# A change to a kernel

A Trainium2 kernel in raw Bass. Each change is traced through the code before it is run; then its result is given, and at the end why.

## The inputs

From the reference program:

~~~python
kernel_name = 'mk_decoder_preln_d1_seqx_r4_104d21'
~~~

The reference program's inputs, by name, type and shape:

~~~text
x: float32 [8, 512, 256]
ctx_1024: float32 [8, 512, 256]
mask_BxSxS2_ik1: int32 [8, 512, 512]
L0_attn_ln_g: float32 [256]
L0_attn_ln_b: float32 [256]
L0_attn_w_qkvb: float32 [256, 1024]
L0_attn_b_qkvb: float32 [1024]
L0_attn_w_out: float32 [256, 256]
L0_attn_b_out: float32 [256]
L0_xattn_gamma: float32 [256]
L0_xattn_beta: float32 [256]
L0_ffn_ln_g: float32 [256]
L0_ffn_ln_b: float32 [256]
L0_ffn_w1: float32 [1024, 256]
L0_ffn_w2: float32 [256, 1024]
~~~

## The kernel

This version passes the check below. Parts that the changes do not touch are left out, as marked.

~~~python
import math
from contextlib import ExitStack
import numpy as np
import concourse.bass as bass
from concourse import mybir
F32 = mybir.dt.float32
BF16 = mybir.dt.bfloat16
I32 = mybir.dt.int32
ALU = mybir.AluOpType
ACT = mybir.ActivationFunctionType
AX = mybir.AxisListType
P = 128
B, S, D = 8, 512, 256
NH, HD = 16, 16
NW = S // P
NT = B * NW
DC = D // P
FF = 1024
FC = FF // P
CT = 16
NCK = S // CT
CW = NH * CT
CONSTS = 16
SEED = float(0x5F3759DF)
# ... lines 25 to 37 left out
ORDER = [(0, 0), (0, 1), (0, 2), (1, 0), (1, 1), (1, 2), (0, 3), (1, 3)] + [(b, w) for b in range(2, B) for w in range(NW)]
# ... lines 39 to 62 left out
class Chain:
    def __init__(self, engine, sem):
        self.engine, self.sem, self.k = engine, sem, 0
    def issue(self, instruction):
        self.k += 1
        instruction.then_inc(self.sem, 1)
        return self.k
    def need(self, place):
        self.engine.wait_ge(self.sem, place)
    def __call__(self, instruction):
        self.need(self.issue(instruction))
    def restart(self):
        self.engine.sem_clear(self.sem)
        self.k = 0
def decoder(nc, x, ctx, mask, ln_g, ln_b, w_qkvb, b_qkvb, w_out, b_out, x_gamma, x_beta,
# ... lines 78 to 83 left out
    with ExitStack() as stack:
        def sb(name, shape, dt=F32):
            return stack.enter_context(nc.sbuf_tensor(name, shape, dt))
        def sem(name):
            return stack.enter_context(nc.semaphore(name))
# ... lines 89 to 119 left out
        def take(n):
            at[0] += n
            assert at[0] <= ARENA
            return arena[:, at[0] - n:at[0]]
        y = arena[:, ARENA - NT * D:ARENA].rearrange("p (n d) -> p n d", n=NT)
        xc = y
# ... lines 126 to 131 left out
        sq = take(CW)
        betas_at = at[0]
        beta = [take(CW) for _ in range(4)]
        attn = [take(NH * P) for _ in range(2)]
        PR = take(1920)
        third = at[0]
        G1, G2, G3, G4 = take(1024), take(512), take(512), take(128)
        prod = take(1024)
        red = take(128)
        assert at[0] - third >= NW * (D + S)
        sexp_flat, kexp_flat, wq_flat = take(NH * P), take(NH // 2 * P), take(DC * 4 * D)
        sexp = sexp_flat.rearrange("p (h n) -> p h n", h=NH)
        kexp = kexp_flat.rearrange("p (b n) -> p b n", b=NH // 2)
# ... lines 145 to 150 stand in the diff
            ctx_s.append(arena[:, c0:c0 + NW * D].rearrange("p (k n) -> p k n", k=NW))
            mask_s.append(arena[:, m0:m0 + NW * S].bitcast(I32).rearrange("p (w n) -> p w n", w=NW))
        ctxT = [wq_flat[:, k * DC * S:(k + 1) * DC * S].rearrange("p (c n) -> p c n", c=DC) for k in range(2)]
        logit = [PR[:, k * S:(k + 1) * S] for k in range(2)]
        nmax, psumr, rsum = ([PR[:, 2 * S + 4 * e + k:2 * S + 4 * e + k + 1] for k in range(4)] for e in range(3))
# ... lines 156 to 160 left out
        gT = take(NT * FF)
# ... lines 162 to 170 left out
        kq = [padded[:, 2 * k + 1, :] for k in range(4)]
# ... lines 172 to 174 left out
        qe = take_work(2 * CW).rearrange("p (f e t) -> p f e t", f=DC, e=2)
# ... lines 176 to 234 left out
        flag = few(2, I32)
        ps = [stack.enter_context(nc.psum_tensor(f"ps{k}", [P, 512], F32)) for k in range(4)]
        psG = stack.enter_context(nc.psum_tensor("psG", [P, 1024], F32))
        psX = stack.enter_context(nc.psum_tensor("psX", [P, 512], F32))
        psY = stack.enter_context(nc.psum_tensor("psY", [P, 512], F32))
        psT = [psG[:, 0:512], psG[:, 512:1024]]
        psO = [psX[:, 0:D], psY[:, 0:D]]
        tok_ps = [ps[3], psX, psY]
        psS, psR = ps[3], [psX, psY]
        (consts, dve, pool_own, tern_ready, tern_T, tern_out, abs_ready, abs_sum,
         stat_ready, biases_ready, factors_ready, rounded, bounded, x_sums) = [sem(n) for n in (
             "consts dve pool_own tern_ready tern_T tern_out abs_ready abs_sum "
             "stat_ready biases_ready factors_ready rounded bounded x_sums").split()]
# ... lines 248 to 256 stand in the diff
             "xn_ready xr_ready").split()]
        (s_mm, uT_mm, g1_mm, g2_mm, ret_mm, rn_T, att_mm, k_mm, q_mm, beta_mm, n_mm, o_mm, w_mm, xn_T) = [
            sem(n) for n in ("s_mm uT_mm g1_mm g2_mm ret_mm rn_T att_mm k_mm q_mm beta_mm n_mm o_mm w_mm "
                             "xn_T").split()]
        att_masked, xb_ready, seeded, half_masked, pool_chain = (sem(n) for n in "att_masked xb_ready seeded half_masked pool_chain".split())
        ctx_in = [sem(f"ctx_in{k}") for k in range(4)]
        (ctx_T, ctxT_ready, q_ready, q_T, qT_ready, logit_mm, logit_ready, prob_ready,
         prob_T, probT_ready, pv_ready, y_ready) = [sem(n) for n in (
             "ctx_T ctxT_ready q_ready q_T qT_ready logit_mm logit_ready prob_ready "
             "prob_T probT_ready pv_ready y_ready").split()]
        (hq_ready, hq_T, hqT_ready, up_mm, act_own, gabs,
         gr_ready, gc_ready, ga_ready, gd_ready, down_mm, out_ready, stored) = [sem(n) for n in (
             "hq_ready hq_T hqT_ready up_mm act_own gabs "
             "gr_ready gc_ready ga_ready gd_ready down_mm out_ready stored").split()]
        yn_ready, hr_ready, tok_mm, picked, cand_ready = [sem(n) for n in "yn_ready hr_ready tok_mm picked cand_ready".split()]
        (means_known, squares_known, q_known, yn_known, hn_known, hn_ready, xbeta_ready, y_scaled, x2_ready, h_scaled,
         h_ready, h_last, habs_ready, cand_taken) = [sem(n) for n in (
             "means_known squares_known q_known yn_known hn_known hn_ready xbeta_ready y_scaled x2_ready h_scaled "
             "h_ready h_last habs_ready cand_taken").split()]
        found = sem("found")
        part = [sem(f"part{k}") for k in range(2)]
        whole = [sem(f"whole{k}") for k in range(2)]
        slow_part = [sem(f"slow_part{k}") for k in range(2)]
        slow_whole = [sem(f"slow_whole{k}") for k in range(2)]
        slow_own = [sem(f"slow_own{k}") for k in range(2)]
        scale_ready = [sem(f"scale_ready{k}") for k in range(2)]
# ... lines 283 to 299 left out
        def load_x(engine, k, b):
            first, last = X_GROUPS[k]
            rows = x[b:b + 1, first * CT:last * CT, :].rearrange("a (n t) d -> t (a n) d", t=CT)
            engine.dma_start(xc[b * CT:(b + 1) * CT, first:last, :], rows).then_inc(x_in[k], 16)
        @block.sync
        def _(sp):
            for b in range(B // 2):
                load_x(sp, 0, b)
            for c in range(DC):
                sp.dma_start(wq_s[:, c, :], w_qkvb[c * P:(c + 1) * P, :]).then_inc(w_in, 16)
            for b in range(B):
                load_x(sp, 1, b)
            sp.dma_start(wo_s, w_out.rearrange("(c p) n -> p c n", p=P)).then_inc(wo_in, 16)
            sp.dma_start(bb_s, everywhere(b_out)).then_inc(wo_in, 16)
            for b in range(B):
                load_x(sp, 2, b)
            sp.dma_start(wraw[0], w1.rearrange("(c p) n -> p c n", p=P)).then_inc(wraw_in, 16)
            sp.dma_start(wraw[1], w2.rearrange("(c p) n -> p c n", p=P)).then_inc(wraw_in, 16)
            def context(b):
                sp.dma_start(ctx_s[b % 4], ctx_v[:, b:b + 1].rearrange("p a k d -> p (a k) d")).then_inc(ctx_in[b % 4], 16)
                sp.dma_start(mask_s[b % 4], mask_v[:, b:b + 1].rearrange("p a w t -> p (a w) t")).then_inc(ctx_in[b % 4], 16)
            for j in range(NCK):
                w, c = j // 8, j % 8
                if j == 10:
                    sp.wait_ge(tern_ready, 8)
                    for b in range(2):
                        context(b)
                if j == NCK - 2:
                    sp.wait_ge(ret_mm, NCK)
                    for t, vec in ((xg_s, x_gamma), (xb_s, x_beta), (fg_s, f_g), (fb_s, f_b)):
                        sp.dma_start(t[:, :], everywhere(vec)).then_inc(const_in, 16)
                if j == NCK - 1:
                    sp.wait_ge(u_done, NCK)
                    context(2)
                sp.wait_ge(x_done, j + 1)
                for b in range(B):
                    sp.dma_start(xs[c * CT:(c + 1) * CT, w * B + b, :], xc[b * CT:(b + 1) * CT, j, :]).then_inc(xs_in[w], 16)
            sp.wait_ge(o_mm, NCK)
            context(3)
            for b in range(4, B):
                sp.wait_ge(pv_ready, LAST[b - 4] + 1)
                context(b)
            with sp.Fori(0, NW) as w:
                with sp.Fori(0, B) as b:
                    sp.wait_ge(out_ready, w * B + b + 1 + C)
                    sp.dma_start(out_v[:, bass.ds(w, 1), bass.ds(b, 1)].rearrange("p a c d -> p (a c) d"),
                                 xs[:, bass.ds(w * B + b, 1), :]).then_inc(stored, 16)
            sp.wait_ge(stored, 16 * NT)
        @block.gpsimd
        def _(pool):
            G = nc.gpsimd
            G.memset(ident[:, :], 0.0).then_inc(pool_own, 1)
            G.memset(block16[:, :], -1.0).then_inc(pool_own, 1)
            G.memset(ones[:, :], 1.0).then_inc(consts, 1)
            pool.wait_ge(pool_own, 2)
            blocks = block16[:, :].rearrange("p (h i) -> p h i", h=NH // DC)
            G.affine_select(out=blocks, in_=blocks, compare_op=ALU.is_ge, fill=0.0, base=0,
                            pattern=[[-HD, NH // DC], [0, HD]], channel_multiplier=1).then_inc(pool_own, 1)
            pool.wait_ge(pool_own, 3)
            G.affine_select(out=blocks, in_=blocks, compare_op=ALU.is_ge, fill=0.0, base=HD - 1,
                            pattern=[[HD, NH // DC], [0, HD]], channel_multiplier=-1).then_inc(consts, 1)
# ... lines 361 to 363 left out
            G.tensor_copy(ident_b[:, :], ident[:, :]).then_inc(consts, 1)
            G.memset(cbuf, 0.0).then_inc(consts, 1)
            for k in range(5):
                G.memset(padded[:, 2 * k, :], 0.0).then_inc(consts, 1)
            G.memset(kexp.rearrange("p b n -> p (b n)"), 0.0).then_inc(consts, 1)
            G.memset(sexp.rearrange("p h n -> p (h n)"), 0.0).then_inc(consts, 1)
            G.memset(ust.rearrange("p e n -> p (e n)"), 0.0).then_inc(consts, 1)
            G.memset(G3, 0.0).then_inc(consts, 1)
            pool.wait_ge(consts, 14)
            g3 = G3.rearrange("p (q t s) -> p q t s", t=2, s=4)
            for t in range(2):
                G.memset(g3[:, :, t, 2 + t], 1.0).then_inc(consts, 1)
            def mask_attention(j):
                pool.wait_ge(att_out, 4 * (j + 1))
                keys = attn[j % 2].rearrange("p (h t) -> p h t", h=NH)
                G.affine_select(out=keys, in_=keys, compare_op=ALU.is_ge, fill=0.0, base=0,
                                pattern=[[0, NH], [1, P]], channel_multiplier=-1).then_inc(half_masked, 1)
                pool.wait_ge(half_masked, j + 1)
                pairs = attn[j % 2].rearrange("p (h b t) -> p h b t", h=NH, t=CT)
                G.affine_select(out=pairs, in_=pairs, compare_op=ALU.is_ge, fill=0.0, base=0,
                                pattern=[[0, NH], [-CT, B], [0, CT]], channel_multiplier=1).then_inc(att_masked, 1)
            own = Chain(pool, pool_chain)
            def key_norms(m):
                pool.wait_ge(seeded, m + 1)
                ss, root, sqr = nrm
                for n in range(3):
                    own(G.tensor_tensor(sqr, root, root, ALU.mult))
                    own(G.tensor_tensor(sqr, sqr, ss, ALU.mult))
                    own(G.tensor_scalar(sqr, sqr, -0.5, 1.5, ALU.mult, ALU.add))
                    if n < 2:
                        own(G.tensor_tensor(root, root, sqr, ALU.mult))
# ... lines 395 to 400 stand in the diff
                G.tensor_scalar(t, t, ROUND + 1.0, ROUND - 1.0, ALU.min, ALU.max).then_inc(bounded, 1)
            for m in range(3):
                key_norms(m)
            pool.wait_ge(wo_in, 32)
            for j in range(NCK):
                pool.wait_ge(u_done, j + 1)
                pool.wait_ge(xr_ready, j + 1)
                G.tensor_tensor(xc[:, j, :], xc[:, j, :], bb_s, ALU.add).then_inc(xb_ready, 1)
# ... lines 409 to 414 stand in the diff
            def beta_added(n):
                b, w = ORDER[n]
                i = w * B + b
                pool.wait_ge(q_ready, n + 1)
                G.tensor_tensor(xs[:, i, :], xs[:, i, :], xb_s, ALU.add).then_inc(xbeta_ready, 1)
            def attended_added(n):
# ... lines 421 to 424 left out
                G.tensor_tensor(y[:, i, :], y[:, i, :], xg_s, ALU.mult).then_inc(y_scaled, 1)
                pool.wait_ge(y_scaled, n + 1)
                G.tensor_tensor(xs[:, i, :], xs[:, i, :], y[:, i, :], ALU.add).then_inc(x2_ready, 1)
            def hidden_scaled(n):
# ... lines 429 to 431 left out
                G.tensor_tensor(t, t, fg_s, ALU.mult).then_inc(h_scaled, 1)
                pool.wait_ge(h_scaled, n + 1)
                G.tensor_tensor(t, t, fb_s, ALU.add).then_inc(h_ready, 1)
# ... lines 435 to 443 left out
                for k in HIDDEN_AT.get(n, ()):
                    if k < ON_POOL:
                        hidden_scaled(k)
# ... lines 447 to 452 stand in the diff
                    rows = slice(32 * r, 32 * r + 32)
                    for e in range(2):
                        cols = slice(32 * r + HD * e, 32 * r + HD * e + HD)
                        last = A.activation(sexp[rows, :, cols],
                                            psS[rows, :].rearrange("p (h n) -> p h n", n=32)[:, :, HD * e:HD * e + HD],
                                            ACT.Copy, scale=nparity[rows, e:e + 1])
                last.then_inc(sexp_act, 1)
            def updates_out(j):
                act.wait_ge(u_done, j + 1)
                act.wait_ge(uT_mm, j)
                A.activation(upd.rearrange("p (h t) -> p h t", t=CT),
                             cbuf.rearrange("p (h s) -> p h s", s=48)[:, :, 0:CT], ACT.Copy).then_inc(upd_out, 1)
# ... lines 465 to 471 left out
            def keys_spread(j):
                act.wait_ge(kt_ready, j + 1)
                act.wait_ge(s_mm, j)
                for r in range(4):
                    rows = slice(32 * r, 32 * r + 32)
# ... lines 477 to 479 left out
            def attention_out(j, r):
                act.wait_ge(att_mm, 4 * j + r + 1)
                if r == 0 and j >= 1:
                    act.wait_ge(o_mm, j - 1)
                A.activation(attn[j % 2][:, r * 512:(r + 1) * 512], ps[(2, 0)[r % 2]][:, :], ACT.Copy).then_inc(att_out, 1)
            def keys(m):
                act.wait_ge(k_mm, m + 1)
                act.wait_ge(n_mm, m)
                for f in range(DC):
                    A.activation(kq[m % 4][:, f * P:(f + 1) * P], ps[1][:, f * P:(f + 1) * P], ACT.Identity,
                                 bias=bcol[:, DC + f:DC + f + 1])
                    last = A.activation(sq[:, f * P:(f + 1) * P], ps[1][:, f * P:(f + 1) * P], ACT.Square,
                                        bias=bcol[:, DC + f:DC + f + 1])
                last.then_inc(kraw_ready, 1)
            def outputs_turned(j):
                act.wait_ge(o_mm, j + 1)
# ... lines 496 to 501 stand in the diff
                    last = A.activation(kq[m % 4][:, CW + f * P:CW + (f + 1) * P], ps[2][:, f * P:(f + 1) * P], ACT.Identity,
                                        bias=bcol[:, f:f + 1])
                last.then_inc(dq_ready, 1)
            def betas(m):
                act.wait_ge(beta_mm, m + 1)
                for f in range(DC):
                    last = A.activation(beta[m % 4][:, f * P:(f + 1) * P], ps[0][:, f * P:(f + 1) * P], ACT.Sigmoid,
                                        bias=bcol[:, 3 * DC + f:3 * DC + f + 1])
                last.then_inc(beta_ready, 1)
            def scaled_by_feature(m):
                act.wait_ge(xn_T, m + 1)
                for c in range(DC):
                    last = A.activation(nT[m % 4][:, c, :], ps[0][:, c * P:(c + 1) * P], ACT.Identity,
                                        bias=lnb_s[:, c:c + 1], scale=lng_s[:, c:c + 1])
                last.then_inc(nT_ready, 1)
            def queries_by_parity(j):
                act.wait_ge(att_mm, 4 * j)
# ... lines 519 to 575 left out
            def weights_turned(q):
                act.wait_ge(tern_T, q + 1)
                if q < 2:
                    A.activation(w1t[:, q, :], ps[q][:, :].bitcast(BF16), ACT.Copy).then_inc(tern_out, 1)
                else:
                    A.activation(flat(w2t[:, 4 * (q - 2):4 * (q - 2) + 4, :]), psT[q - 2].bitcast(BF16), ACT.Copy).then_inc(tern_out, 1)
            def row_sums(i):
# ... lines 583 to 586 left out
                A.activation(scrap[i % 2], xs[:, i, :], ACT.Copy, accum_out=s1[:, i:i + 1]).then_inc(act_own, 1)
            def row_means(w):
                act.wait_ge(act_own, (w + 1) * B)
                A.activation(qs[:, w * B:(w + 1) * B], s1[:, w * B:(w + 1) * B], ACT.Copy, scale=-1.0 / D).then_inc(means_known, 1)
# ... lines 591 to 618 left out
            def context_whole(b, c):
                act.wait_ge(ctx_T, DC * b + c + 1)
                A.activation(ctxT[b][:, c, :], context_bank(b, c), ACT.Copy).then_inc(ctxT_ready, 1)
            def context_piece(b, p):
# ... lines 623 to 625 left out
                A.activation(ctxT[b % 2][:, p // 2, p % 2 * D:p % 2 * D + D], piece_bank, ACT.Copy).then_inc(ctxT_ready, 1)
# ... lines 627 to 634 left out
            def query_turned(n):
# ... lines 636 to 638 left out
                A.activation(flat(nT[n % 2][:, :, :]), query_bank(n), ACT.Copy, scale=-1.0 / math.sqrt(D)).then_inc(qT_ready, 1)
# ... lines 640 to 645 left out
            def probabilities_turned(n):
# ... lines 647 to 649 left out
                A.activation(probT[n % 2], ps[prob_bank(n)][:, :], ACT.Copy).then_inc(probT_ready, 1)
# ... lines 651 to 671 left out
            def exists(i):
                return 0 <= i < NCK
# ... lines 674 to 684 left out
            scaled_by_feature(0)
            normed_x(1)
            act.wait_ge(bias_in, 128)
# ... lines 688 to 694 stand in the diff
            act.wait_ge(consts, CONSTS)
# ... lines 696 to 702 stand in the diff
                    queries_by_parity(j)
                    if j < NCK - 1:
                        keys_spread(j)
                if exists(j - 1):
                    updates_turned(j - 1)
                if j == NCK:
# ... lines 709 to 712 left out
                if exists(j):
                    attention_out(j, 0)
                    attention_out(j, 1)
                if exists(m + 2):
                    normed_x(m + 2)
                if exists(j):
# ... lines 719 to 721 left out
                if exists(j):
                    early_work(j)
                    early_stats(j)
                if exists(j - 1):
                    outputs_turned(j - 1)
                if exists(m):
# ... lines 728 to 733 stand in the diff
                    query(0)
                    query(1)
                    context_whole(0, 0)
# ... lines 737 to 764 left out
            def quantised(i):
# ... lines 766 to 768 left out
                A.activation(hq[i % 2][:, :], absb[i % 2][:, :], ACT.Copy, bias=-ROUND).then_inc(hq_ready, 1)
            def turned(i):
# ... lines 771 to 773 left out
                A.activation(hqT[i % 2][:, :], psT[i % 2].bitcast(BF16), ACT.Copy).then_inc(hqT_ready, 1)
            def gelu(i, f):
                n = i * FC + f
                act.wait_ge(up_mm, n + 1)
                A.activation(gT[:, n * 512:(n + 1) * 512], ps[n % 3][:, :], ACT.Gelu, scale=deq[:, 0:1]).then_inc(gabs, 1)
# ... lines 779 to 794 left out
            def scaled(u):
# ... lines 796 to 804 left out
            scaled(0)
            scaled(1)
            for u in range(NT):
                if u + 2 < NT:
                    scaled(u + 2)
# ... lines 810 to 812 left out
        def _(v):
            V = nc.vector
            own = Chain(v, dve)
# ... lines 816 to 823 stand in the diff
                    own(V.tensor_tensor(m, dst, dst, ALU.mult))
                    own(V.scalar_tensor_tensor(m, m, -0.5, t, ALU.mult, ALU.mult))
                    own(V.scalar_tensor_tensor(dst, m, 1.5, dst, ALU.add, ALU.mult))
            def input_factors(n0, n1, total, gain, squares):
                t, f, m = (ap[:, :, n0:n1] for ap in (variances, factors, newton))
                for e, (by, floor) in enumerate(((1.0, LN_EPS), (1.0 + LN_EPS, LN_EPS * LN_EPS))):
                    own.issue(V.tensor_scalar(t[:, e, :], squares, by / D, floor, ALU.mult, ALU.add))
# ... lines 831 to 833 left out
                own.issue(V.scalar_tensor_tensor(sh, total, gain, rs, ALU.mult, ALU.mult))
                own.issue(V.scalar_tensor_tensor(mu, total, gain, both, ALU.mult, ALU.mult))
                V.tensor_scalar(rs, rs, 1.0, None, ALU.add).then_inc(stat_ready, 1)
                own.need(own.k)
            def input_stats(n0, n1):
# ... lines 839 to 842 left out
                total, apart, squares = (T[k][:, n0:n1] for k in range(3))
                own.issue(V.tensor_tensor(total, a, b, ALU.add))
                apart_known = own.issue(V.tensor_tensor(apart, a, b, ALU.subtract))
                own.issue(V.tensor_tensor(squares, c, e, ALU.add))
                own.need(apart_known)
                own(V.tensor_tensor(apart, apart, apart, ALU.mult))
                own(V.scalar_tensor_tensor(squares, apart, 0.25 * D, squares, ALU.mult, ALU.add))
                input_factors(n0, n1, total, -0.5, squares)
            def ternary_factors():
                v.wait_ge(abs_sum, 1)
                own(V.tensor_reduce(wsum[:, :], ps[1][:, 32:40].rearrange("p (k n) -> p k n", k=2), AX.X, ALU.add))
                own(V.tensor_scalar(gam[:, :], wsum[:, :], 1.0 / (FF * D), 1e-5, ALU.mult, ALU.add))
                V.reciprocal(rgam[:, :], gam[:, :]).then_inc(factors_ready, 1)
            C16 = cbuf.rearrange("p (h s) -> p h s", s=48)[:, :, 0:CT]
            g1 = G1.rearrange("p (h t s) -> p h t s", t=8, s=8)
# ... lines 858 to 863 stand in the diff
                for t in range(1, CT):
                    if t % 4 == 3:
                        continue
                    if t % 2:
                        own(V.tensor_tensor(red[:, 0:NH], g4h[:, :, t // 2], C16[:, :, t - 1], ALU.mult))
                        own(V.tensor_tensor(C16[:, :, t], C16[:, :, t], red[:, 0:NH], ALU.add))
                    elif t % 4 == 2:
                        a = t // 4
                        part = prod[:, 0:NH * 8].rearrange("p (h t s) -> p h t s", t=2, s=4)
                        own(V.tensor_tensor(part, g3h[:, :, a].rearrange("p h (t s) -> p h t s", s=4),
                                            C16[:, :, 4 * a:4 * a + 4].rearrange("p h (a s) -> p h a s", a=1).broadcast_to([P, NH, 2, 4]),
                                            ALU.mult))
                        last = V.tensor_reduce(C16[:, :, t:t + 2], part, AX.X, ALU.add)
                        if t == CT - 2:
                            last.then_inc(u_done, 1)
                            v.wait_ge(u_done, j + 1)
# ... lines 880 to 893 left out
            def keys_normed(m):
                v.wait_ge(rn_T, m + 1)
                key = kq[m % 4][:, 0:CW]
                V.tensor_tensor(key, key, turned_norms_bank(m)[:, 0:CW], ALU.mult).then_inc(k_ready, 1)
            def updates_turned(j):
                v.wait_ge(s_mm, j)
                V.transpose(utm, cbuf.rearrange("p (b s) -> p b s", s=96)[:, :, 0:64]).then_inc(ut_ready, 1)
            def over_s(ap, n):
# ... lines 902 to 925 stand in the diff
                                    G4.rearrange("p (q a b) -> p q a b", a=2, b=1)[:, :, 1].broadcast_to([P, NH * 4, 2]), ALU.mult))
# ... lines 927 to 944 stand in the diff
                for r in range(2):
                    rows = slice(32 * r, 32 * r + 32)
                    last = V.tensor_tensor(sexp[rows, :, 32 * r:32 * r + 32], psS[rows, :].rearrange("p (h n) -> p h n", n=32),
                                           block16[rows, 32 * r:32 * r + 32].rearrange("p (a n) -> p a n", a=1).broadcast_to([32, NH, 32]),
                                           ALU.mult)
                last.then_inc(sexp_dve, 1)
            def key_norms(m):
# ... lines 952 to 962 stand in the diff
                V.transpose(kt, kq[m % 4][:, 0:CW]).then_inc(kt_ready, 1)
            def start_chunk(m):
                v.wait_ge(ret_mm, m + 1)
                v.wait_ge(upd_out, m)
                for f in range(DC):
                    heads = slice(f * B, (f + 1) * B)
                    last = V.scalar_tensor_tensor(C16[:, heads],
                                                  psR[m % 2][:, :].rearrange("p (h k t) -> p h k t", k=2, t=CT)[:, heads, 0],
                                                  bcol[:, 2 * DC + f:2 * DC + f + 1],
                                                  beta[m % 4].rearrange("p (h t) -> p h t", t=CT)[:, heads], ALU.add, ALU.mult)
                last.then_inc(c_ready, 1)
                v.wait_ge(c_ready, m + 1)
            def x_added(j):
                v.wait_ge(w_mm, j + 1)
                v.wait_ge(xb_ready, j + 1)
                V.tensor_tensor(xc[:, j, :], xc[:, j, :], ps[2][:, 0:D], ALU.add).then_inc(x_done, 1)
            def early_norms():
                v.wait_ge(squares_known, 3 * B)
                n = 3 * B
                own(V.tensor_scalar(T[0][:, 0:n], s2[:, 0:n], 1.0 / D, LN_EPS, ALU.mult, ALU.add))
                rsqrt(qr[:, 0:n], T[0][:, 0:n], T[3][:, 0:n])
                V.tensor_tensor(qs[:, 0:n], qs[:, 0:n], qr[:, 0:n], ALU.mult).then_inc(q_known, 1)
# ... lines 985 to 1061 left out
            def exists(i):
                return 0 <= i < NCK
# ... lines 1064 to 1072 left out
            v.wait_ge(bias_in, 16 * 4 * DC)
            key_norms(0)
            keys_normed(0)
# ... lines 1076 to 1084 stand in the diff
                    solve(0, {4: ((keys_normed, 1), (far_products, 1), (key_norms, 2)), 12: ((keys_normed, 2),)})
                elif exists(j):
                    solve(j, {4: ((keys_normed, j + 2),)} if exists(j + 2) else {})
                if exists(j) and j < NCK - 1:
# ... lines 1089 to 1103 stand in the diff
                if exists(j + 1):
                    state(j + 1)
                if exists(j + 3):
                    key_norms(j + 3)
# ... lines 1108 to 1114 stand in the diff
                    near_products(j + 2)
                if exists(j + 1):
                    if j == 2:
                        v.wait_ge(x_sums, 3 * 17)
                        input_factors(8, NCK, mean[:, 8:NCK], 1.0, rstd[:, 8:NCK])
                    if j + 1 == NCK - 1:
# ... lines 1121 to 1386 left out
        def _(pe):
            M = nc.tensor
            def ternary_sums():
                pe.wait_ge(abs_ready, 8)
                pe.wait_ge(kraw_ready, 9)
                M.matmul(ps[1][:, 32:40], ones[:, :], wabs[:, :], start=True, stop=True).then_inc(abs_sum, 1)
# ... lines 1393 to 1402 left out
            def state(j):
                pe.wait_ge(ut_ready, j + 1)
# ... lines 1405 to 1409 left out
            def updates_turned(j):
                pe.wait_ge(upd_out, j + 1)
                pe.wait_ge(att_out, 4 * (j + 1))
                pe.wait_ge(beta_ready, min(j + 4, NCK))
                pe.wait_ge(nT_ready, min(j + 5, NCK))
                for f in range(DC):
                    last = M.transpose(ps[0][:, f * P:(f + 1) * P], upd[:, f * P:(f + 1) * P], ident[:, :])
                last.then_inc(uT_mm, 1)
            def near_gram(m):
                pe.wait_ge(prod2, m + 1)
                pe.wait_ge(pre1, m + 1)
                M.matmul(psG[:, 0:512], block16[:, :], PR[:, 1024:1536], start=True, stop=True)
                M.matmul(psG[:, 512:896], block16[:, :], PR[:, 1536:1920], start=True, stop=True).then_inc(g2_mm, 1)
# ... lines 1423 to 1428 stand in the diff
                pe.wait_ge(sexp_dve, m)
                pe.wait_ge(sexp_act, m)
                pe.wait_ge(k_ready, m + 1)
                pe.wait_ge(dq_ready, m + 1)
                rows = kq[m % 4].rearrange("p (k h t) -> p h k t", k=2, t=CT)
                into = psR[m % 2][:, :].rearrange("p (h k t) -> p h k t", k=2, t=CT)
                for h in range(NH):
                    last = M.matmul(into[:, h], sexp[:, h, :], rows[:, h], start=False, stop=True, skip_group_check=True)
                last.then_inc(ret_mm, 1)
            def norms_turned(m):
                pe.wait_ge(rn_ready, m + 1)
                pe.wait_ge(k_ready, m)
                if m == 8:
                    pe.wait_ge(factors_ready, 1)
# ... lines 1443 to 1462 stand in the diff
                    for c in range(DC):
                        last = M.matmul(out[:, f * P:(f + 1) * P], wq_s[:, c, first:first + P], nT[m % 4][:, c, :],
                                        start=c == 0, stop=c == DC - 1)
                last.then_inc(sem, 1)
            def queries(m):
                pe.wait_ge(dq_ready, m)
                pe.wait_ge(nT_ready, m + 1)
                project(ps[2], m, 0, q_mm)
            def betas(m):
                project(ps[0], m, 3, beta_mm)
            def keys(m):
                pe.wait_ge(seeded, m)
                if m >= 3:
                    pe.wait_ge(k_ready, m)
# ... lines 1477 to 1492 left out
            def outputs(j):
# ... lines 1494 to 1496 left out
                for r in range(4):
                    for f in range(DC):
                        for e in range(2):
                            at_ = r * 512 + (2 * f + e) * P
                            cols = slice(f * P + 32 * r, f * P + 32 * r + 32)
                            last = M.matmul(into[32 * r:32 * r + 32, f, 1], ust[:, e, cols],
# ... lines 1503 to 1505 left out
            def mixed(j, m):
                if m < NCK:
                    pe.wait_ge(dq_ready, m + 1)
# ... lines 1509 to 1515 stand in the diff
            def turn(m):
                pe.wait_ge(xn_ready, m + 1)
                pe.wait_ge(beta_ready, m)
                for c in range(DC):
                    last = M.transpose(ps[0][:, c * P:(c + 1) * P], xn[m % 2][:, c * P:(c + 1) * P], ident[:, :])
                last.then_inc(xn_T, 1)
            def context_whole(b, c):
# ... lines 1523 to 1530 stand in the diff
            def context_piece(b, p):
                pe.wait_ge(ctx_in[b % 4], 32 * (b // 4 + 1))
                pe.wait_ge(ctxT_ready, PIECES[b] + p)
                for u in range(2):
                    last = M.transpose(piece_bank[:, u * P:(u + 1) * P],
                                       ctx_s[b % 4][:, p % 2 * 2 + u, p // 2 * P:(p // 2 + 1) * P], ident[:, :])
                last.then_inc(ctx_T, 1)
            def query(n):
# ... lines 1539 to 1541 left out
                for c in range(DC):
                    last = M.transpose(query_bank(n)[:, c * P:(c + 1) * P], xn[n % 2][:, c * P:(c + 1) * P], ident[:, :])
                last.then_inc(q_T, 1)
            def logits(n):
                b, _ = ORDER[n]
                pe.wait_ge(ctxT_ready, PIECES[b + 1])
                pe.wait_ge(qT_ready, n + 1)
                if n == 0:
                    pe.wait_ge(k_ready, NCK)
                elif n == 2:
                    pe.wait_ge(ust_ready, NCK)
                elif n >= 3:
                    pe.wait_ge(logit_ready, n - 2)
                for c in range(DC):
                    last = M.matmul(logit_bank(n), nT[n % 2][:, c, :], ctxT[b % 2][:, c, :], start=c == 0, stop=c == DC - 1)
                last.then_inc(logit_mm, 1)
            def probabilities(n):
                pe.wait_ge(prob_ready, n + 1)
                if n == 1:
                    pe.wait_ge(x_done, NCK)
                elif n >= 2:
                    pe.wait_ge(probT_ready, n - 1)
                for u in range(NW):
                    last = M.transpose(ps[prob_bank(n)][:, u * P:(u + 1) * P], prob[n % 2][:, u * P:(u + 1) * P], ident[:, :])
                last.then_inc(prob_T, 1)
            def attend(n):
                b, _ = ORDER[n]
# ... lines 1569 to 1571 left out
                for u in range(NW):
                    last = M.matmul(psO[n % 2], probT[n % 2][:, u * P:(u + 1) * P], ctx_s[b % 4][:, u, :],
                                    start=u == 0, stop=u == NW - 1)
                last.then_inc(pv_ready, 1)
            def exists(i):
                return 0 <= i < NCK
# ... lines 1578 to 1604 left out
            for j in range(NCK + 1):
                m = j + 3
                if exists(j - 1):
                    if j - 1 < NCK - 1:
                        state(j - 1)
                if j >= 1 and exists(j):
                    near_gram(j)
                    retrieval(j)
                if exists(j - 1):
                    updates_turned(j - 1)
                if j == NCK:
                    logits(1)
                    query(2)
                    context_whole(1, 0)
                    context_whole(1, 1)
# ... lines 1620 to 1627 stand in the diff
                        norms_turned(j + 2)
                if exists(j - 1):
                    outputs(j - 1)
                if exists(m):
                    pe.wait_ge(att_out, 4 * j + 3)
                    queries(m)
                    pe.wait_ge(att_out, 4 * j + 4)
                    betas(m)
                    keys(m)
                if exists(j - 1):
                    mixed(j - 1, m)
                if exists(j + 1):
                    if exists(j - 1):
                        pe.wait_ge(oT_ready, j)
                        pe.wait_ge(c_ready, j)
# ... lines 1643 to 1670 left out
            def combine(part_s, whole_s):
                with pe.Fori(0, BITS + 1) as r:
                    pe.wait_ge(part_s, r + 1)
                    M.matmul(psX[:, 0:1], ones[:, :], acc2[:, 0:1], start=True, stop=True).then_inc(whole_s, 1)
# ... lines 1675 to 1679 left out
                M.matmul(psX[:, 0:2], ones[0:1, :], row2b[0:1, :], start=True, stop=True).then_inc(whole_s, 1)
            def quantile(k):
                pe.wait_ge(part[k], 1)
                M.matmul(psX[:, 0:1], ones[:, :], acc2[:, 0:1], start=True, stop=True).then_inc(whole[k], 1)
                pe.wait_ge(part[k], 1 + EDGES)
                M.matmul(psX[:, 0:EDGES], ones[:, :], counts, start=True, stop=True).then_inc(whole[k], 1)
                for r in range(ROUNDS[k]):
                    pe.wait_ge(part[k], 4 + EDGES + 3 * r)
                    M.matmul(psX[:, 0:3], ones_b, shares[:, 0:3], start=True, stop=True).then_inc(whole[k], 1)
# ... lines 1689 to 1695 left out
                M.matmul(psX[:, 0:len(columns)], ones[0:1, :], row3[0:1, 0:len(columns)], start=True, stop=True).then_inc(whole[k], 1)
# ... lines 1697 to 1721 left out
            def up_by_token(i, f):
                n, r, half = i * FC + f, f // 2, f % 2
# ... lines 1724 to 1770 left out
~~~

## The check

Each version is built for the chip and then run in the instruction-level simulator with its race detector on. The run must end, and the outputs must be finite and agree with the reference within bounds. A version can fail by a data race, a semaphore race, a deadlock, NaN or inf, wrong values, a read of memory that it has not written, or a refusal by the build. The simulator fills memory that was never written with NaN and refuses most reads of bytes that still belong to an earlier tile. The race detector takes semaphore waits and drains, with what follows from them, as order. Queue order serves between TensorE's matmuls and transposes, except in the row-tile case below; on another engine it does not order a compute instruction's write after an earlier compute instruction's read, whatever the distance. It also counts as data races, when nothing orders them, two engines on one PSUM bank and 32-partition quadrant, reads included; two matmuls from different row tiles of one tiling mode into one bank and quadrant; and two Pool instructions in which different Q7 cores both read or both write the same 16 partitions, the cores being counted from each operand's start partition. A wait on an engine's compute instruction covers its earlier compute instructions. Most reads of SBUF or PSUM bytes last written under another tensor's name are refused, padding included.

## Change 1, to the kernel above

~~~diff
--- before.py
+++ after.py
@@ -145,6 +145,8 @@
         wq_s = wq_flat.rearrange("p (c n) -> p c n", c=DC)
         bb_s = take(D)
         block16 = take(P)
+        kb = take(CW)
+        mixed_out = [take(D) for _ in range(2)]
         nT += [take(D).rearrange("p (c t) -> p c t", c=DC) for _ in range(2)]
         assert at[0] <= ARENA - NT * D, at[0]
         for c0, m0 in ((third, third + NW * D), (betas_at, betas_at + 4 * CW + NH * P)):
@@ -248,9 +250,9 @@
         w_in, ln_in, bias_in, wo_in, wraw_in, const_in = (sem(n) for n in "w_in ln_in bias_in wo_in wraw_in const_in".split())
         x_in = [sem(f"x_in{k}") for k in range(len(X_GROUPS))]
         xs_in = [sem(f"xs_in{k}") for k in range(4)]
-        (u_done, ut_ready, pre1, pre2, prod1, prod2, sexp_dve, kt_ready, rn_ready, k_ready, c_ready, x_done) = [
-            sem(n) for n in ("u_done ut_ready pre1 pre2 prod1 prod2 sexp_dve kt_ready rn_ready k_ready c_ready "
-                             "x_done").split()]
+        (u_done, ut_ready, pre1, pre2, pre3, prod1, prod2, sexp_dve, kt_ready, rn_ready, k_ready, c_ready, x_done, wo_out) = [
+            sem(n) for n in ("u_done ut_ready pre1 pre2 pre3 prod1 prod2 sexp_dve kt_ready rn_ready k_ready c_ready "
+                             "x_done wo_out").split()]
         (sexp_act, upd_out, ust_ready, kexp_ready, att_out, kraw_ready, oT_ready, dq_ready, beta_ready, nT_ready, qe_ready,
          xn_ready, xr_ready) = [sem(n) for n in (
              "sexp_act upd_out ust_ready kexp_ready att_out kraw_ready oT_ready dq_ready beta_ready nT_ready qe_ready "
@@ -395,6 +397,10 @@
                 pool.wait_ge(rn_T, m)
                 wide = [t.rearrange("p (h a) -> p h a", a=1).broadcast_to([P, NH, HD]) for t in (sqr, root)]
                 G.tensor_tensor(rn_wide.rearrange("p (h d) -> p h d", d=HD), wide[0], wide[1], ALU.mult).then_inc(rn_ready, 1)
+            def x_added(j):
+                pool.wait_ge(wo_out, j + 1)
+                pool.wait_ge(xb_ready, j + 1)
+                G.tensor_tensor(xc[:, j, :], xc[:, j, :], mixed_out[j % 2], ALU.add).then_inc(x_done, 1)
             def bounded_weights(p):
                 pool.wait_ge(rounded, p + 1)
                 t = wraw_piece(p)
@@ -409,6 +415,8 @@
                 mask_attention(j)
                 if j + 3 < NCK:
                     key_norms(j + 3)
+                if j >= 1:
+                    x_added(j - 1)
                 if j in (6, 7):
                     for p in range(4 * (j - 6), 4 * (j - 6) + 4):
                         bounded_weights(p)
@@ -447,6 +455,13 @@
         @block.scalar
         def _(act):
             A = nc.scalar
+            def far_out(m):
+                act.wait_ge(g1_mm, 2 * (m + 1))
+                act.wait_ge(u_done, m)
+                A.activation(G1, psG[:, :], ACT.Copy).then_inc(pre1, 1)
+            def near_out(m):
+                act.wait_ge(g2_mm, m + 1)
+                A.activation(G2, psG[:, 0:512], ACT.Copy).then_inc(pre2, 1)
             def state(j):
                 act.wait_ge(s_mm, j)
                 for r in range(2, 4):
@@ -496,6 +511,11 @@
                 act.wait_ge(w_mm, j)
                 A.activation(oT.rearrange("p (h t) -> p h t", t=CT),
                              psR[j % 2][:, :].rearrange("p (h k t) -> p h k t", k=2, t=CT)[:, :, 1], ACT.Copy, scale=-1.0).then_inc(oT_ready, 1)
+            def mixed_copied(j):
+                act.wait_ge(w_mm, j + 1)
+                if j >= 2:
+                    act.wait_ge(x_done, j - 1)
+                A.activation(mixed_out[j % 2], ps[2][:, 0:D], ACT.Copy).then_inc(wo_out, 1)
             def queries(m):
                 act.wait_ge(q_mm, m + 1)
                 for f in range(DC):
@@ -688,7 +708,11 @@
             for m in range(3):
                 queries(m)
                 betas(m)
+                if m == 2:
+                    far_out(0)
                 keys(m)
+                if m == 2:
+                    near_out(0)
                 scaled_by_feature(m + 1)
                 normed_x(m + 2)
             act.wait_ge(biases_ready, 1)
@@ -696,7 +720,9 @@
             for j in range(NCK + 1):
                 m = j + 3
                 if j >= 1 and exists(j):
+                    far_out(j)
                     state(j)
+                    near_out(j)
                 if exists(j - 1):
                     updates_out(j - 1)
                 if exists(j):
@@ -728,6 +754,8 @@
                     queries(m)
                     betas(m)
                     keys(m)
+                if exists(j - 1) and j < NCK:
+                    mixed_copied(j - 1)
                 if exists(m + 1):
                     scaled_by_feature(m + 1)
                 if j == NCK - 1:
@@ -816,8 +844,7 @@
             v.sem_inc(out_ready, C)
             T = [t[:, 0:NT] for t in tmp]
             def seed(dst, t):
-                own(V.tensor_scalar(dst.bitcast(I32), t.bitcast(I32), 1, None, ALU.logical_shift_right))
-                own(V.tensor_scalar(dst.bitcast(I32), dst.bitcast(I32), -1.0, SEED, ALU.mult, ALU.add))
+                own(V.tensor_scalar(dst.bitcast(I32), t.bitcast(I32), -0.5, SEED, ALU.mult, ALU.add))
             def rsqrt(dst, t, m):
                 seed(dst, t)
                 for _ in range(3):
@@ -858,6 +885,8 @@
             g2 = G2.rearrange("p (q t s) -> p q t s", t=4, s=4)
             g3 = G3.rearrange("p (q t s) -> p q t s", t=2, s=4)
             def solve(j, between):
+                v.wait_ge(pre1, j + 1)
+                v.wait_ge(pre2, j + 1)
                 g2h = G2.rearrange("p (h a n) -> p h a n", a=2, n=16)
                 g3h = G3.rearrange("p (h a n) -> p h a n", a=4, n=8)
                 g4h = G4.rearrange("p (h a) -> p h a", a=8)
@@ -902,24 +931,12 @@
                 return ap.rearrange("p q (t a) -> p q t a", a=1).broadcast_to([P, ap.shape[1], ap.shape[2], n])
             def over_t(ap, n):
                 return ap.rearrange("p q (a s) -> p q a s", a=1).broadcast_to([P, ap.shape[1], n, ap.shape[2]])
-            def scale_far(m):
-                v.wait_ge(g1_mm, 2 * (m + 1))
-                v.wait_ge(beta_ready, m + 1)
-                bt = beta[m % 4].rearrange("p (q t) -> p q t", t=16)[:, :, 8:16]
-                V.tensor_tensor(g1, psG[:, :].rearrange("p (h t s) -> p h t s", t=8, s=8), over_s(bt, 8),
-                                ALU.mult).then_inc(pre1, 1)
-            def scale_near(m):
+            def near_out(m):
                 v.wait_ge(g2_mm, m + 1)
-                bt = beta[m % 4]
-                V.tensor_tensor(g2, psG[:, 0:512].rearrange("p (q t s) -> p q t s", t=4, s=4),
-                                over_s(bt.rearrange("p (q t) -> p q t", t=8)[:, :, 4:8], 4), ALU.mult)
-                V.tensor_tensor(g3[:, :, :, 0:2], psG[:, 512:768].rearrange("p (q t s) -> p q t s", t=2, s=2),
-                                over_s(bt.rearrange("p (q t) -> p q t", t=4)[:, :, 2:4], 2), ALU.mult)
-                own.issue(V.tensor_tensor(G4, psG[:, 768:896], bt.rearrange("p (q t) -> p q t", t=2)[:, :, 1], ALU.mult))
-                odd = "p (q a) -> p q a"
-                V.tensor_tensor(g3[:, :, 1, 2], psG[:, 768:896].rearrange(odd, a=2)[:, :, 1],
-                                bt.rearrange("p (q t) -> p q t", t=4)[:, :, 3], ALU.mult).then_inc(pre2, 1)
-                v.wait_ge(pre2, m + 1)
+                V.tensor_copy(g3[:, :, :, 0:2], psG[:, 512:768].rearrange("p (q t s) -> p q t s", t=2, s=2))
+                own.issue(V.tensor_copy(G4, psG[:, 768:896]))
+                V.tensor_copy(g3[:, :, 1, 2], psG[:, 768:896].rearrange("p (q a) -> p q a", a=2)[:, :, 1]).then_inc(pre3, 1)
+                v.wait_ge(pre3, m + 1)
                 own.need(own.k)
                 folded = red[:, 0:2 * NH * 4].rearrange("p (q s) -> p q s", s=2)
                 own(V.tensor_tensor(folded, g3[:, :, 0, 0:2],
@@ -927,18 +944,20 @@
                 own.issue(V.tensor_tensor(g3[:, :, 1, 0:2], g3[:, :, 1, 0:2], folded, ALU.add))
             def far_products(m):
                 v.wait_ge(k_ready, m + 1)
+                v.wait_ge(beta_ready, m + 1)
                 v.wait_ge(g1_mm, 2 * m)
-                key = kq[m % 4][:, 0:CW].rearrange("p (q t) -> p q t", t=16)
+                own(V.tensor_tensor(kb, kq[m % 4][:, 0:CW], beta[m % 4], ALU.mult))
+                key, scaled = (t.rearrange("p (q t) -> p q t", t=16) for t in (kq[m % 4][:, 0:CW], kb))
                 V.tensor_tensor(PR[:, 0:1024].rearrange("p (q t s) -> p q t s", t=8, s=8),
-                                over_s(key[:, :, 8:16], 8), over_t(key[:, :, 0:8], 8), ALU.mult).then_inc(prod1, 1)
+                                over_s(scaled[:, :, 8:16], 8), over_t(key[:, :, 0:8], 8), ALU.mult).then_inc(prod1, 1)
             def near_products(m):
                 v.wait_ge(g2_mm, m)
                 for n, first in ((4, 1024), (2, 1536)):
-                    key = kq[m % 4][:, 0:CW].rearrange("p (q t) -> p q t", t=2 * n)
+                    key, scaled = (t.rearrange("p (q t) -> p q t", t=2 * n) for t in (kq[m % 4][:, 0:CW], kb))
                     V.tensor_tensor(PR[:, first:first + 16 * 8 * n].rearrange("p (q t s) -> p q t s", t=n, s=n),
-                                    over_s(key[:, :, n:2 * n], n), over_t(key[:, :, 0:n], n), ALU.mult)
-                key = kq[m % 4][:, 0:CW].rearrange("p (q t) -> p q t", t=2)
-                V.tensor_tensor(PR[:, 1792:1920], key[:, :, 1], key[:, :, 0], ALU.mult).then_inc(prod2, 1)
+                                    over_s(scaled[:, :, n:2 * n], n), over_t(key[:, :, 0:n], n), ALU.mult)
+                key, scaled = (t.rearrange("p (q t) -> p q t", t=2) for t in (kq[m % 4][:, 0:CW], kb))
+                V.tensor_tensor(PR[:, 1792:1920], scaled[:, :, 1], key[:, :, 0], ALU.mult).then_inc(prod2, 1)
             def state(j):
                 v.wait_ge(s_mm, j)
                 v.wait_ge(ret_mm, j)
@@ -952,11 +971,10 @@
                 v.wait_ge(n_mm, m + 1)
                 v.wait_ge(rn_ready, m)
                 ss, root, _ = nrm
-                squares, half = ps[1][:, 0:NH], ps[1][:, NH:2 * NH]
+                squares = ps[1][:, 0:NH]
                 own(V.tensor_scalar(squares, squares, -1.0, NORM_EPS * NORM_EPS, ALU.mult, ALU.max))
                 own.issue(V.tensor_copy(ss, squares))
-                own(V.tensor_scalar(half.bitcast(I32), squares.bitcast(I32), 1, None, ALU.logical_shift_right))
-                own(V.tensor_scalar(root.bitcast(I32), half.bitcast(I32), -1.0, SEED, ALU.mult, ALU.add))
+                own(V.tensor_scalar(root.bitcast(I32), squares.bitcast(I32), -0.5, SEED, ALU.mult, ALU.add))
                 v.sem_inc(seeded, 1)
             def keys_turned(m):
                 v.wait_ge(kexp_ready, m)
@@ -1076,9 +1094,8 @@
             far_products(0)
             key_norms(1)
             near_products(0)
-            scale_far(0)
             keys_turned(0)
-            scale_near(0)
+            near_out(0)
             start_chunk(0)
             for j in range(NCK + 1):
                 if j == 0:
@@ -1089,15 +1106,13 @@
                     updates_turned(j)
                 if j == 0:
                     near_products(1)
-                if exists(j + 1):
-                    scale_far(j + 1)
                 if j == NCK:
                     masked(0)
                     masked(1)
                     least(0)
                     masked(2)
                     least(1)
-                if exists(j - 1):
+                if j == NCK:
                     x_added(j - 1)
                 if exists(j + 1) and j + 1 < NCK - 1:
                     keys_turned(j + 1)
@@ -1108,7 +1123,7 @@
                 if j == 5:
                     ternary_factors()
                 if exists(j + 1):
-                    scale_near(j + 1)
+                    near_out(j + 1)
                 if exists(j + 2):
                     far_products(j + 2)
                 if exists(j + 2):
@@ -1423,6 +1438,7 @@
             def far_gram(m, f):
                 pe.wait_ge(prod1, m + 1)
                 pe.wait_ge(pre2, m)
+                pe.wait_ge(pre3, m)
                 M.matmul(psG[:, f * 512:(f + 1) * 512], block16[:, :], PR[:, f * 512:(f + 1) * 512],
                          start=True, stop=True).then_inc(g1_mm, 1)
             def retrieval(m):
@@ -1443,20 +1459,21 @@
                 for f in range(DC):
                     last = M.transpose(turned_norms_bank(m)[:, f * P:(f + 1) * P], rn_wide[:, f * P:(f + 1) * P], ident[:, :])
                 last.then_inc(rn_T, 1)
-            def attention(j, r):
-                if r == 0:
+            def attention(j, pair):
+                if pair == 0:
                     pe.wait_ge(qe_ready, j + 1)
                     if j >= 1:
-                        pe.wait_ge(x_done, j - 1)
-                elif r == 1:
+                        pe.wait_ge(wo_out, j - 1)
                     pe.wait_ge(ust_ready, j)
                 else:
-                    pe.wait_ge(att_out, 4 * j + r - 1)
-                rows = slice(32 * r, 32 * r + 32)
+                    pe.wait_ge(att_out, 4 * j + 2)
                 for f in range(DC):
-                    last = M.matmul(ps[(2, 0)[r % 2]][:, f * 2 * P:(f + 1) * 2 * P], kq[j % 4][rows, f * P:(f + 1) * P],
-                                    qe[rows, f].rearrange("p e t -> p (e t)"), start=True, stop=True)
-                last.then_inc(att_mm, 1)
+                    for r in (2 * pair, 2 * pair + 1):
+                        rows = slice(32 * r, 32 * r + 32)
+                        last = M.matmul(ps[(2, 0)[r % 2]][:, f * 2 * P:(f + 1) * 2 * P], kq[j % 4][rows, f * P:(f + 1) * P],
+                                        qe[rows, f].rearrange("p e t -> p (e t)"), start=True, stop=True)
+                        if f == DC - 1:
+                            last.then_inc(att_mm, 1)
             def project(out, m, s, sem):
                 for f in range(DC):
                     first = s * D + f * P
@@ -1509,7 +1526,7 @@
                 else:
                     pe.wait_ge(att_out, min(4 * (j + 2), 4 * NCK))
                 pe.wait_ge(oT_ready, j + 1)
-                pe.wait_ge(x_done, j)
+                pe.wait_ge(wo_out, j)
                 for c in range(DC):
                     last = M.matmul(ps[2][:, 0:D], oT[:, c * P:(c + 1) * P], wo_s[:, c, :], start=c == 0, stop=c == DC - 1)
                 last.then_inc(w_mm, 1)
@@ -1523,8 +1540,9 @@
                 pe.wait_ge(ctx_in[b], 32)
                 if b == 0:
                     pe.wait_ge(pre2, NCK)
+                    pe.wait_ge(pre3, NCK)
                 else:
-                    pe.wait_ge(x_done, NCK - 1)
+                    pe.wait_ge(wo_out, NCK - 1)
                 for u in range(NW):
                     last = M.transpose(context_bank(b, c)[:, u * P:(u + 1) * P], ctx_s[b][:, u, c * P:(c + 1) * P], ident[:, :])
                 last.then_inc(ctx_T, 1)
@@ -1620,8 +1638,7 @@
                     pe.wait_ge(ctxT_ready, 4)
                 for f in range(2):
                     if exists(j):
-                        attention(j, 2 * f)
-                        attention(j, 2 * f + 1)
+                        attention(j, f)
                     if exists(j + 1):
                         far_gram(j + 1, f)
                     if f == 0 and exists(j + 2):
~~~

### Trace

1. Hunks in order.
 - Arena: `kb` (256 columns) and two `mixed_out` (256 each) are added before the extra `nT`.
 - Semaphores `pre3` and `wo_out` are added.
 - Pool gains `x_added(j)`: it reads `mixed_out[j % 2]`, adds into `xc[:, j, :]`, and increments `x_done`. It is called as `x_added(j - 1)` in trip j.
 - Scalar gains `far_out` (psG to G1, `pre1`), `near_out` (psG bank 0 to G2, `pre2`) and `mixed_copied` (ps[2] to `mixed_out`, `wo_out`).
 - `seed` and `key_norms` replace shift and multiply by one multiply by -0.5 plus SEED.
 - Vector `solve` waits on `pre1` and `pre2`. `near_out` copies G3 and G4 from psG bank 1. The products use keys scaled by beta, held in `kb`. Vector calls `x_added` only at j == NCK.
 - TensorE: `far_gram` also waits on `pre3`; `attention` takes row-tile pairs; three waits on `x_done` become `wo_out`.

2. Space. The additions are 768 fp32 columns, 3 KiB per partition, guarded by `assert at[0] <= ARENA - NT * D`. ARENA and the earlier takes are left out, so the total cannot be formed.

3. Seed. `-0.5 * t + SEED` on the int32 view runs in fp32; the old second instruction also multiplied and added in fp32, so the rounding is of the same kind: tens of units in a 30-bit pattern. The iterations absorb that. `squares` is a 4-byte PSUM read and `root` is in SBUF, both legal.

4. psG handover. Is psG overwritten before it is read? `near_gram(m)` waits `pre1, m + 1`, so `far_out(m)` has read both banks. `far_gram(m)` waits `pre2, m` and `pre3, m`, so both `near_out(m - 1)` parts have read. While they run, Scalar reads columns 0:512 (one bank) and Vector 512:896 (the other), so the banks differ. For m = 0 the waits are zero; for m = 31 they are 31. No fault here.

5. G1 and G2 reuse. `far_out(m)` waits `u_done, m`; `solve(m - 1)` gives the m-th increment on its last reduce, which covers its earlier reads. `near_out(m)` follows on the same Scalar queue after that wait. The readers have `v.wait_ge(pre1, j + 1)` and `v.wait_ge(pre2, j + 1)`. G3 and G4 stay on Vector, behind `v.wait_ge(u_done, j + 1)`. Closed.

6. `kb` reuse. Does `far_products(m + 1)` write while `near_products(m)` reads? In trip 0, `solve(0)` calls `far_products(1)` after `near_out(0)`, which waited `g2_mm, 1`; `near_gram(0)` had waited `prod2, 1`. In trip j, `near_out(j + 1)` waits `g2_mm, j + 2` just before `far_products(j + 2)`. The write-after-read is ordered. The read-after-write is ordered by `own(...)`, which waits at once.

7. Attention pairs. r = 0 and r = 2 go to ps[2], r = 1 and r = 3 to ps[0], so concurrent row tiles use different banks. Pair 1 waits `att_out, 4 * j + 2`, after both pair 0 copies. `att_mm` rises in order r = 0, 1, as `attention_out` expects. ps[2] is free by `wo_out, j - 1`: `mixed_copied(j - 2)` has read it.

8. `mixed_out` reuse. `mixed_copied(j)` for j >= 2 waits `x_done, j - 1`, so `x_added(j - 2)` has read the slot. For j = 30 that is `x_done >= 29`. The only `x_done` increments available then are Pool's, in order. Fine.

9. `x_done` now has two incrementing engines. Pool runs `x_added(0)` to `x_added(30)`, in trips 1 to 31. Vector runs `x_added(31)` at j == NCK = 32. Is Vector's increment ordered after Pool's 31st?
 - Vector waits `w_mm, 32` and `xb_ready, 32`.
 - Pool's trip 31 issues the add that raises `xb_ready` to 32 first, then `mask_attention(31)`, and only then `x_added(30)`. So `xb_ready >= 32` says nothing of `x_added(30)`.
 - `w_mm` 32 comes from `mixed(31)`, which waits on `att_out`, `oT_ready` 32 and `pe.wait_ge(wo_out, j)`, that is 31. `wo_out` 31 is `mixed_copied(30)` on Scalar, which itself waits only `x_done >= 29`.
 - `oT_ready` 32 follows `o_mm` 32, hence `outputs(31)`. Its waits are left out; at most the mask of chunk 31 stands behind them, and that lies before `x_added(30)` on Pool. It covers `x_added(29)`, not `x_added(30)`.
 - The old `pe.wait_ge(x_done, j)` in `mixed` would have given that order; it was replaced by `wo_out`. `context_whole(1, ...)` lost its `x_done, NCK - 1` in the same way.

10. Consequence with numbers. With `x_done` at 30, Pool's `x_added(30)` and Vector's `x_added(31)` are both free to finish first. SyncE runs `sp.wait_ge(x_done, j + 1)`; for j = 30 that is 31. Either increment can meet it. If Vector's does, the DMA of `xc[..., 30, :]` into `xs` reads a row that Pool is still adding to. The wait for 32 is sound, since it needs both. Typical timing would let Pool finish first, because several PE steps lie between, but that is timing and not order.

11. Could a left-out line supply the order? After its loop Pool goes on to `beta_added`, gated by `q_ready`; nothing printed that `mixed(31)` waits on comes from there. `logits(1)` and `query(2)` concern window 1 or 2 of batch 0 and need no row of chunk 30. No printed line closes it.

12. Values. beta comes from `project(ps[0], m, 3, beta_mm)`, with all 256 columns, so it is one value per feature. The old code scaled the Gram result in partition p by `beta[p]`, after block16 had summed over the head's 16 partitions. The new code scales the key before that sum, giving the sum of beta[p']·k_t[p']·k_s[p']. These agree only if beta is constant within a head, and `start_chunk` still multiplies value feature p by its own beta. Whether the inputs make it constant is not printed. If they do not, values shift, but that would show only when outputs are compared.

13. Prologue. `far_out(0)` sits on Scalar before `keys(2)`. TensorE's prologue order is left out, so a cycle there can be neither shown nor excluded.

14. Weighing. The unordered pair of `x_done` increments against SyncE's wait for 31 holds on every schedule as missing order, and the detector would meet it during the run. Wrong values from the beta move rank next, since they are seen only at the end. The forecast is a semaphore race on `x_done`.

Verdict before the run: it fails with a semaphore race (chance of passing: 7 in 100).

### Result

The version failed with a semaphore race.

~~~text
SemaphoreRace: DVE (I-8254) increments semaphore 139:x_done from 31 to 32 and is not ordered after SP (I-359)'s wait for it >= 31, which can be met by Pool (I-1591) (incremented it to 31) and also by this update: on hardware the wait may pass after either.
~~~

## Trying a fix

Steps 9 and 10 found this: DVE's raise of `x_done` from 31 to 32 is `x_added(31)`, Pool's raise to 31 is `x_added(30)`, and SP's wait for 31 may count either. Vector needs to wait for Pool's 31 increments before its own.

~~~diff
--- before.py
+++ after.py
@@ -992,4 +992,5 @@
                 v.wait_ge(c_ready, m + 1)
             def x_added(j):
+                v.wait_ge(x_done, j)
                 v.wait_ge(w_mm, j + 1)
                 v.wait_ge(xb_ready, j + 1)
~~~

Vector runs `x_added` only for chunk 31, so the new wait is for 31, which Pool alone supplies. The last increment then follows all those that SyncE counted. Pool's 31st needs `wo_out` 31 and Vector work of trip 31 at the latest, so no cycle appears in the printed lines. The remaining risk is wrong values: beta now stands inside the head's sum, and beta constant within a head is not shown. That weighs heavily. Chance of passing: 57 in 100.

The patched version passed the check.

The pass confirms that `v.wait_ge(x_done, j)` removes the race, though the patched version was not run on a chip. It cures the fault: Vector's increment now follows the 31 that SyncE's wait counts. The patch gives up the overlap of Vector's last add, and of Vector's work behind it, with Pool's `x_added(30)`. Putting the wait in TensorE's `mixed` for chunk 31 could serve too, untested. The forecast's fear of wrong values did not come true within the check's bounds.

## Why change 1 failed

The rule at work: an increment that a `>=` wait did not count is safe if it is ordered after the wait, or after the increments that the wait counted. Before the change, Vector issued every `x_added` in the printed code, each increment of `x_done` after the one before, so one engine's order protected SyncE's waits.

On a chip (not run), if Vector finished first, SyncE would send chunk 30 from `xc` while Pool may still be adding. The Trainium skill's overview says engines are ordered only through semaphores, so harm is possible, though the usual timing makes it unlikely.

The trace in hindsight. The forecast before the first run was right. Step 9 decided it, with "`xb_ready >= 32` says nothing of `x_added(30)`" and the replaced wait in `mixed`. Step 10's "The wait for 32 is sound, since it needs both" holds.

Step 9 leaned on the left-out waits of `outputs`, and step 13 on a left-out prologue; the cycle it left open did not occur, since the patched version ran to its end. Step 12's doubt about beta concerns lines that the patched version leaves alone, so that product order stays within the check's bounds with these inputs. Whether beta is constant within a head stays unprinted.

To carry over. When part of a counting semaphore's increments moves to another engine, check for each wait, and for each increment of either engine that it does not count, that this increment is ordered after the wait, or after the increments that the wait counts, especially where the waits that gave that order were changed to another semaphore.
